# Relational graph convolution with normalized node rows and per-type edge sums

A Trainium2 kernel in Tile, and a series of changes to it. Each change is traced through the code, then its result is given.

The main loop walks edge tiles of 128 edges, two to a unit, and loads the source rows of each tile into `msgs` either by one indirect gather or, for chosen tiles, by 128 single-row DMAs queued on SP and ACT. `edge_sums` multiplies the rows by one-hot windows into a PSUM bank, and `add_sums` adds a finished unit into the ring buffer `acc`, which holds six groups of nodes plus overflow columns. When `plan.last[g]` is reached, the group's products, bias and store are queued, and its slot is prepared for group `g + SLOTS`. Row loads from `h32` are taken out of the automatic dependency tracking and are ordered by explicit semaphores: `counters` for single-row tiles and `landings` for gathers. Other accesses are ordered by tracked dependencies and by manual ones, such as those on `added`, `summed` and `latest`.

## The inputs

The reference program's inputs, by name, type and shape:

~~~text
x: float32 [12500, 256]
src: int32 [212500]
dst: int32 [212500]
edge_type_8: int32 [212500]
L0_gnn_weight: float32 [8, 256, 256]
L0_gnn_h_bias: float32 [256]
L0_gnn_loop_weight: float32 [256, 256]
~~~

## The kernel

This version passes the check below. Parts that the changes do not touch are left out, as marked.

~~~python
import dataclasses
from contextlib import ExitStack
import concourse.bass as bass
import concourse.tile as tile
from concourse import mybir
from concourse.masks import make_identity, make_lower_triangular
from concourse._compat import with_exitstack
F32 = mybir.dt.float32
BF16 = mybir.dt.bfloat16
U8 = mybir.dt.uint8
I32 = mybir.dt.int32
AF = mybir.ActivationFunctionType
ALU = mybir.AluOpType
AX = mybir.AxisListType
PSUM = bass.MemoryType.PSUM
DRAM = bass.MemoryType.DRAM
SYNC_DEP = mybir.DependencyInfo(mybir.DependencyClass.Sync, mybir.DependencyReason.DATA)
DVE = mybir.EngineType.DVE
SP = mybir.EngineType.SP
ACT = mybir.EngineType.Activation
P = 128
EPS = 1e-5
ALPHA = 0.5
XG = 4
EDGES = 272
RAW = 80
SPARE = 42
BEFORE = 32
WIDE = 336
SHIFT = 7
LASTS = 22
PLACES = 32
TURNS = 256
NEAR = 8
WIN = 22
TAPER = 1
REACH = ((0, 13), (5, 17))
GROUP = 128
SLOTS = 6
CLEARED = 3
RING = GROUP * SLOTS
MSGS = 66
AHEAD = 64
STARTED = 24
STEEP = 2
NARROW = 170
SLOPE = 5
NEXT = 24
CLOSE = 8
SINGLE = 54
PLACED = (25, 53)
CLOSING = 15
SOONER = 64
FETCH = 4
SOURCES = ((0, 28, "SP"), (28, 24, "ACT"), (52, 20, "ACT"), (72, 32, "SP"), (104, 24, "ACT"))
HOLD = 8
FAR = 40
STORE = 44
COUNTERS = 4
LANDINGS = 68
QUAD = 4
LEAD = 4
PAIR = 2
LAG = 1
BANKS = 4
DELAY = 6
REST = 3
SOON = 8
LOOPS = 3
BATCH = 4
SHARED = 3
ROWS = 6
STAGED = 10
FIRST = 4
LATE = -4
PREP = 232
LOADED = 20
EARLY = 30
HELD = 30
SETTLE = 4
ROOM = 5
SHARE = 1.15
OVERDUE = 24
REGS = 16
class Plan:
    def __init__(self, N, E):
        U = PAIR * P
# ... lines 88 to 101 left out
        s = 6.5 * (E / 4) ** 0.5 + EDGES
        lines = [(U, 0), (a, first - RAW * a)]
        last = (1.05 * a, 1.05 * (first - RAW * a) - 0.05 * E - 0.8 * EDGES + s)
        self.low = [(a * N / E, (b - s) * N / E) for a, b in [*lines, last]]
        self.high = [(a * N / E, (b + s) * N / E) for a, b in lines]
        rest = N % GROUP if N > GROUP else 0
        self.skew = GROUP - rest if rest else 0
        self.starts = [0, *range(rest, N, GROUP)] if rest else list(range(0, N, GROUP))
        self.ends = self.starts[1:] + [N]
        self.NG = len(self.starts)
        self.last = [
            min([NU - 1, *(int((e + 2 - b) / a) + 1 for a, b in self.low)]) for e in self.ends]
        self.last[-1] = NU - 1
        self.first = [
            max(0, min(int((s - WIN - 2 - b) / a) for a, b in self.high) - 1) if s else 0
            for s in self.starts]
        self.blocks = [
            [k for k in range(1, NB)
             if max(a * (RAW + P * (k - 1)) + b for a, b in self.low) <= e + NEAR
             and max(a * min(NU - 1, RAW + P * k - 1) + b for a, b in self.high) + WIN + LASTS + 2 >= s]
            for s, e in zip(self.starts[::XG], self.starts[XG::XG] + [N])]
        self.typed = min([q for q, b in enumerate(self.blocks) if b], default=len(self.blocks))
        assert XG * self.typed >= SLOTS
def general_path(tc, x, src, dst, etype, bias, out, h32, w, wl, ident):
    nc = tc.nc
    N, D = x.shape
    E = src.shape[0]
    KC = D // P
    R = w.shape[2] // D
    with tc.tile_pool(name="gd", bufs=1, space=DRAM) as gd, \
            tc.tile_pool(name="gc", bufs=1) as gc, \
            tc.tile_pool(name="gs", bufs=1) as gs, \
            tc.tile_pool(name="gp", bufs=1, space=PSUM) as gp:
        hx = gd.tile([N * R, D], F32, name="hx")
        acc = gd.tile([N + P, D], F32, name="gacc")
        before = gc.tile([P, P], F32, name="before")
        make_lower_triangular(nc, before, val=1.0, diag=False)
        spare = gc.tile([P, 1], F32, name="spare")
        nc.gpsimd.iota(spare, pattern=[[0, 1]], base=N, channel_multiplier=1,
                       allow_small_or_imprecise_dtypes=True)
        bias_bc = gc.tile([P, D], F32, name="bias_bc")
        nc.sync.dma_start(
            bias_bc, bass.AP(tensor=bias.tensor, offset=bias.offset, ap=[[0, P], [1, D]]))
        def at(a, start, n):
            return a[start : start + n] if isinstance(start, int) else a[bass.ds(start, n)]
        def nodes(d0, n):
            hr = gs.tile([P, D], F32, name="g_hr")
            nc.sync.dma_start(hr[:n], at(h32, d0, n))
            xr = gs.tile([P, D], F32, name="g_xr")
            nc.sync.dma_start(xr[:n], at(x, d0, n))
            pt = gp.tile([P, KC, P], F32, name="g_pt")
            for c in range(KC):
                nc.tensor.transpose(pt[:, c, :n], hr[:n, c * P : (c + 1) * P], ident[:n, :n])
            ht = gs.tile([P, KC, P], F32, name="g_ht")
            nc.vector.tensor_copy(ht[:, :, :n], pt[:, :, :n])
            ph = gp.tile([P, D], F32, name="g_ph")
# ... lines 158 to 162 left out
            hs = gs.tile([P, R, D], F32, name="g_hs")
            for r in range(R):
                pr = gp.tile([P, D], F32, name="g_pr")
# ... lines 166 to 172 left out
        def edges(e0, n):
            column = [[1, n], [1, 1]]
            c = {}
            for name, a in (("s", src), ("d", dst), ("t", etype)):
                i = gs.tile([P, 1], I32, name=f"g_{name}")
                nc.sync.dma_start(i[:n], at(a, e0, n).rearrange("(p q) -> p q", q=1))
                c[name] = gs.tile([P, 1], F32, name=f"g_{name}f")
                nc.vector.tensor_copy(c[name][:n], i[:n])
            row = gs.tile([P, P], I32, name="g_row")
            nc.sync.dma_start(row[:n, :n], at(dst, e0, n).unsqueeze(0).to_broadcast([n, n]))
            same = gs.tile([P, P], F32, name="g_same")
            nc.vector.tensor_copy(same[:n, :n], row[:n, :n])
            nc.vector.tensor_scalar(same[:n, :n], same[:n, :n], c["d"][:n], None, op0=ALU.is_equal)
            earlier = gs.tile([P, P], F32, name="g_earlier")
            nc.vector.tensor_mul(earlier[:n, :n], same[:n, :n], before[:n, :n])
            moved = gs.tile([P, 1], F32, name="g_moved")
            nc.vector.tensor_reduce(moved[:n], earlier[:n, :n], AX.X, ALU.max)
            away = gs.tile([P, 1], F32, name="g_away")
            nc.vector.tensor_sub(away[:n], spare[:n], c["d"][:n])
            nc.vector.tensor_mul(away[:n], away[:n], moved[:n])
            to = gs.tile([P, 1], I32, name="g_to")
            nc.vector.tensor_add(to[:n], away[:n], c["d"][:n])
            of = gs.tile([P, 1], I32, name="g_of")
            nc.vector.scalar_tensor_tensor(
                of[:n], c["s"][:n], float(R), c["t"][:n], op0=ALU.mult, op1=ALU.add)
            m = gs.tile([P, D], F32, name="g_m")
# ... lines 199 to 201 left out
            ps = gp.tile([P, D], F32, name="g_ps")
            nc.tensor.matmul(ps[:n], same[:n, :n], m[:n], start=True, stop=True)
            ss = gs.tile([P, D], F32, name="g_ss")
# ... lines 205 to 227 left out
):
    nc = tc.nc
    N, D = x.shape
    E = src.shape[0]
    R = weight.shape[0]
    KC = D // P
    C = R * WIN
# ... lines 235 to 238 left out
    NT = plan.NT
    U = PAIR * P
    NU = plan.NU
    EU = plan.EU
    NB = plan.NB
    TB, SB = (R - 1).bit_length(), SHIFT
# ... lines 245 to 248 left out
    dram = ctx.enter_context(tc.tile_pool(name="dram", bufs=1, space=DRAM))
    h32 = dram.tile([N, D], F32, name="h32")
    h32_bytes = h32.bitcast(U8).rearrange("n d -> (n d)").unsqueeze(0)
    const = ctx.enter_context(tc.tile_pool(name="const", bufs=1))
    ident = const.tile([P, P], F32, name="ident")
    eps = const.tile([P, 1], F32, name="eps")
    ones = const.tile([P, 1], F32, name="ones")
    w = const.tile([P, KC, R * D], F32, name="w")
    wl = const.tile([P, KC, D], F32, name="wl")
    low = const.tile([P, NB], F32, name="low")
    high = const.tile([P, NB], F32, name="high")
    counts = const.tile([P, NB], F32, name="counts")
    line = const.tile([P, XG * GROUP], F32, name="line")
    ones_b = const.tile([P, P], BF16, name="ones_b")
    zero = const.tile([P, 1], F32, name="zero")
    unused = const.tile([P, D], BF16, name="unused")
    later = const.tile([P, 2], F32, name="later")
    steps = const.tile([P, 2], F32, name="steps")
    middle = const.tile([P, 2], F32, name="middle")
    own = const.tile([P, 2], F32, name="own")
    rank = const.tile([P, 1], F32, name="rank")
    taper = const.tile([P, 2 * PAIR], F32, name="taper")
    flag = const.tile([1, 1], I32, name="flag")
    NK = -(-(N + plan.skew) // RING)
    wraps = const.tile([P, NK], F32, name="wraps")
    def row_of(u):
        return (0, u) if u < RAW else (1 + (u - RAW) // P, (u - RAW) % P)
    NARROWED = max(0, (row_of(NU - 1)[1] + 1 - TAPER) // PAIR * PAIR)
    def reach_of(t):
        b, half, row = place_of(t)
        return REACH[half] if b < NB - 1 or NB > 1 and row < NARROWED else (0, WIN)
    def place_of(t):
        u, i = divmod(t, PAIR)
        half = 0 if PAIR * u + 1 == NT else PAIR - 1 - i
        b, row = row_of(u)
        return b, half, row
    with ExitStack() as main:
        ring = main.enter_context(tc.tile_pool(name="ringp", bufs=1))
        acc = ring.tile([P, KC, R, RING + 2 * WIN], F32, name="acc")
        ep = main.enter_context(tc.tile_pool(name="ep", bufs=1))
        rowp = main.enter_context(tc.tile_pool(name="rowp", bufs=ROWS))
        idx = main.enter_context(tc.tile_pool(name="idx", bufs=2))
        cols = main.enter_context(tc.tile_pool(name="cols", bufs=2))
        small = main.enter_context(tc.tile_pool(name="small", bufs=4))
        msgs = main.enter_context(tc.tile_pool(name="msgs", bufs=MSGS // PAIR))
        ohs = main.enter_context(tc.tile_pool(name="ohs", bufs=2 + LEAD // QUAD))
        early = main.enter_context(tc.tile_pool(name="early", bufs=1))
        marks = main.enter_context(tc.tile_pool(name="marks", bufs=1))
        selves = main.enter_context(tc.tile_pool(name="selves", bufs=SLOTS + 1))
        types = main.enter_context(tc.tile_pool(name="types", bufs=2))
        ps_e = main.enter_context(tc.tile_pool(name="ps_e", bufs=1, space=PSUM))
        banks = [ps_e.tile([P, 512], F32, name=f"ps{i}") for i in range(BANKS)]
        ps_c = main.enter_context(tc.tile_pool(name="ps_c", bufs=1, space=PSUM))
        fixed = ps_c.tile([P, 512], F32, name="fixed")
# ... lines 303 to 305 left out
        ps_d = main.enter_context(tc.tile_pool(name="ps_d", bufs=1, space=PSUM))
        pt = ps_d.tile([P, 512], F32, name="pt")
        ps_o = main.enter_context(tc.tile_pool(name="ps_o", bufs=1, space=PSUM))
        outs = [ps_o.tile([P, 2, D], F32, name=f"po{i}") for i in range(2)]
        msg, oh, offsets, kind = {}, {}, {}, {}
        firsts, stops, loops, marked, typed, gidx, col = {}, {}, {}, {}, {}, {}, {}
        added, zeroed, listed, finished = {}, {}, set(), set()
        single, fetches, stores = {}, {SP: [], ACT: []}, []
        counters = [tc.alloc_semaphore(f"rows{i}") for i in range(COUNTERS)]
        fetched, summed = {}, {}
        landings = [tc.alloc_semaphore(f"landed{i}") for i in range(LANDINGS)]
        landed = {}
        state = {"h32": None}
        runs = {}
        def in_run(kind, i, last):
            name, count = runs.get(kind, (None, 0))
            key = f"{kind}{count}"
            if last:
                if name is not None:
                    tc.declare_fence(i.ins, group=key)
                runs[kind] = (None, count + 1)
            else:
                tc.no_tile_sem_insts.add(i.ins.name)
                tc.add_to_no_dep_group(key, i.ins)
                runs[kind] = (key, count)
            return i
        filled_in = {}
        def natural():
            return {name: ep.tile([P, WIDE + 1], I32, name=f"nat_{name}") for name in "std"}
        def fill_in(b):
            nat = filled_in[b] = natural()
            nat["spans"] = small.tile([P, 2], I32, name="spans")
# ... lines 338 to 342 left out
        def load_indices(b):
# ... lines 344 to 368 left out
            return nat
        def turned(got, cols, to):
            def turn():
                for i in range(PAIR):
# ... lines 373 to 375 left out
            return [lambda: shared(
                turn, [(2, lambda: nc.vector.tensor_copy(to(), pt[:, :U]))], wait=SETTLE)]
        def work_tile(got, name, tag, dtype=F32):
            got[name] = ep.tile(
                [P, U if tag == 3 else WIDE], dtype, tag=f"work{tag}", name=name)
            return got[name]
        def core(got, name):
            return got[name][:, BEFORE : BEFORE + EDGES]
        def kept_sources(b, got):
            def keep():
                single[b] = idx.tile([P, P], I32, name="single")
                nc.vector.tensor_single_scalar(
                    single[b], got["sf"][:, :P], float(D * 4), op=ALU.mult)
# ... lines 389 to 397 left out
        def sources(b, got):
            if b == 0:
                def copy():
                    nc.vector.tensor_copy(work_tile(got, "sf", 2)[:, :U], got["s"][:, :U])
                return [copy, *turned(
                    got, "sf", lambda: gidx.setdefault(b, idx.tile([P, U], I32, name="gidx")))]
            def rises():
                nc.vector.tensor_tensor(
                    work_tile(got, "rise", 0), got["d"][:, 1:], got["d"][:, :WIDE], op=ALU.subtract)
            def layout():
# ... lines 408 to 421 left out
                if n < P:
                    beyond = small.tile([P, 1], F32, name="beyond")
# ... lines 424 to 426 left out
            def spans():
                start, stop, n = plan.parts[b - 1]
                v = slice(got["v"], got["v"] + 1)
                apart = small.tile([P, 1], F32, name="apart")
                nc.vector.tensor_tensor(
                    apart, got["spans"][:, 1:2], got["spans"][:, 0:1], op=ALU.subtract)
                got["from_"] = small.tile([P, 1], F32, name="from_")
# ... lines 434 to 436 left out
                got["again"] = small.tile([P, 1], F32, name="again")
# ... lines 438 to 440 left out
            def stays():
                nc.vector.tensor_scalar(
                    work_tile(got, "stay", 1), got["rise"], 0.0, None, op0=ALU.is_equal)
                firsts[b] = small.tile([P, 1], F32, name="firsts")
                nc.vector.tensor_copy(firsts[b], got["d"][:, BEFORE : BEFORE + 1])
            def shifts():
                nc.vector.scalar_tensor_tensor(
                    work_tile(got, "code", 2), got["d"][:, :WIDE], got["from_"], got["stay"],
                    op0=ALU.subtract, op1=ALU.mult)
            def codes():
                nc.vector.scalar_tensor_tensor(
                    got["code"], got["code"], float(R), got["t"][:, :WIDE], op0=ALU.mult, op1=ALU.add)
            def packs():
                nc.vector.scalar_tensor_tensor(
                    packed, got["s"][:, :WIDE], float(1 << (TB + SB)), got["code"],
                    op0=ALU.mult, op1=ALU.add)
# ... lines 457 to 468 left out
            return [rises, *([layout] if fresh else []), spans, stays, shifts, codes, packs, *compacted(got, TB, SB, WIDE), unpacks,
                    *turned(got, "sf", lambda: gidx.setdefault(b, idx.tile([P, U], I32, name="gidx"))),
                    *kept_sources(b, got)]
        def last_edges(b, got):
            if b == 0:
                return []
            def selves_():
                nc.vector.tensor_tensor(
                    work_tile(got, "same", 5)[:, :EDGES], core(got, "s"), core(got, "d"),
                    op=ALU.is_equal)
            def ends():
                nc.vector.scalar_tensor_tensor(
                    work_tile(got, "end", 2)[:, :EDGES], core(got, "rise"), 1.0, got["same"][:, :EDGES],
                    op0=ALU.is_equal, op1=ALU.mult)
            def ours():
                got["ends"] = small.tile([P, 1], F32, name="number")
# ... lines 485 to 487 left out
            def moves():
                nc.vector.scalar_tensor_tensor(
                    core(got, "rise"), core(got, "d"), firsts[b], line[:, :EDGES],
                    op0=ALU.subtract, op1=ALU.subtract)
            def codes():
                nc.vector.scalar_tensor_tensor(
                    core(got, "rise"), core(got, "rise"), -2.0 * R, core(got, "t"),
                    op0=ALU.mult, op1=ALU.add)
            def packs():
                nc.vector.scalar_tensor_tensor(
                    packed[:, :EDGES], core(got, "rise"), 1.0, got["end"][:, :EDGES],
                    op0=ALU.add, op1=ALU.mult)
            def number():
                stops[b] = small.tile([P, 1], F32, name="ends")
                nc.vector.tensor_tensor(stops[b], firsts[b], got["ends"], op=ALU.add)
            def kept():
# ... lines 504 to 506 left out
                loops[b] = small.tile([P, 2, PLACES + LASTS], BF16, name="loops")
# ... lines 508 to 523 left out
        def columns(b, got):
# ... lines 525 to 527 left out
            def bases():
                if b == 0:
                    got["first"] = got["d"][:, 0:1]
                else:
                    up = small.tile([P, 1], I32, name="up")
                    nc.vector.tensor_single_scalar(
                        up, got["rest"][:, 0:1], TB, op=ALU.logical_shift_right)
                    got["first"] = small.tile([P, 1], F32, name="first")
                    nc.vector.tensor_tensor(got["first"], up, got["from_"], op=ALU.add)
                got["base"] = small.tile([P, 1], F32, name="base")
# ... lines 538 to 540 left out
            def plain():
                nc.vector.tensor_scalar(
                    work_tile(got, "col", 2)[:, :U], got["d"][:, :U], got["base"], None,
                    op0=ALU.subtract)
# ... lines 545 to 554 left out
            def plain_typed():
                nc.vector.scalar_tensor_tensor(
                    got["col"][:, :U], got["col"][:, :U], float(R), got["t"][:, :U],
                    op0=ALU.mult, op1=ALU.add)
# ... lines 559 to 563 left out
            def plain_sum():
                nc.vector.memset(counts[:, b : b + 1], 0.0)
                nc.vector.tensor_reduce(
                    counts[:RAW, b : b + 1], got["there"][:RAW, :U], AX.X, ALU.add)
            def offs():
                off = small.tile([P, 1], F32, name="off")
                nc.vector.tensor_tensor(off, got["from_"], got["base"], op=ALU.subtract)
                got["add"] = small.tile([P, PAIR], F32, name="add")
# ... lines 572 to 576 left out
            def fits():
                fit = got["fit"] = small.tile([P, 1], F32, name="fit")
# ... lines 579 to 583 left out
                far = small.tile([P, 4], F32, name="far")
# ... lines 585 to 597 left out
            def there():
                nc.vector.tensor_scalar(
                    work_tile(got, "there", 1)[:, :U], line[:, :U], got["again"], None, op0=ALU.is_ge)
            def moved():
                work_tile(got, "col", 2)
                for i, (h, _, _) in enumerate(halves):
                    nc.vector.tensor_scalar(
                        got["col"][:, h], got["rest"][:, h], got["add"][:, i : i + 1], 0.0,
                        op0=ALU.add, op1=ALU.max)
            def to():
                for i, (h, _, n) in enumerate(halves):
                    nc.vector.scalar_tensor_tensor(
# ... lines 610 to 612 left out
                        op0=ALU.is_le, op1=ALU.mult)
            def final():
                nc.vector.tensor_tensor(
                    got["col"][:, :U], got["col"][:, :U], got["there"][:, :U], op=ALU.mult)
            def valid():
                got["valid"] = small.tile([P, 1], F32, name="valid")
# ... lines 619 to 626 left out
            if b == 0:
                return [
                    *kept_sources(b, got), bases, plain, plain_from, plain_to, plain_typed, plain_final, plain_sum, *turned(
                        got, "col", lambda: col.setdefault(b, cols.tile([P, U], F32, name="cols")))]
            return [bases, offs, fits, there, moved, to, final, valid, all_,
                    *turned(got, "col", lambda: col.setdefault(b, cols.tile([P, U], F32, name="cols")))]
        def places(b, got):
            def wraps_():
                got["wrapped"] = small.tile([P, NK], F32, name="wrapped")
                nc.vector.tensor_scalar(
                    got["wrapped"], wraps, got["base"][:, 0:1], None, op0=ALU.is_lt)
            def turns():
                got["turns"] = small.tile([P, 1], F32, name="turns")
                nc.vector.tensor_reduce(got["turns"], got["wrapped"], AX.X, ALU.add)
            def position():
                got["pos"] = small.tile([P, 1], F32, name="pos")
# ... lines 643 to 646 left out
            def turn():
                nc.tensor.transpose(pt[0:1, :P], got["pos"], ident)
            def keep():
                place[b] = small.tile([1, P], I32, name="offs")
                nc.vector.tensor_copy(place[b], pt[0:1, :P])
            return [wraps_, turns, position, lambda: shared(turn, [(2, keep)], wait=SETTLE)]
        def verdict(got):
            def count():
                got["count"] = small.tile([P, 1], F32, name="count")
                nc.vector.tensor_reduce(got["count"], counts, AX.X, ALU.add)
            def total():
                nc.tensor.matmul(pt[0:1, 0:1], got["count"], ones, start=True, stop=True)
            def differs():
                nc.vector.tensor_scalar(flag, pt[0:1, 0:1], float(E), None, op0=ALU.not_equal)
            def compare():
                shared(total, [(2, differs)], wait=SETTLE)
# ... lines 663 to 665 left out
        done = {"norm": 0, "weights": False, "late": [], "tile": None, "free": 0, "step": False}
        def shared(first, then, ready=lambda: True, wait=0):
            if done["tile"] is None:
                first()
                for _, f in then:
                    f()
                return
            jobs.append((first, list(then), ready, done["tile"] + wait, done["step"]))
        def advance(t):
            if active:
# ... lines 676 to 696 left out
        def held():
            return any(j[-1] for j in active) or any(j[-1] for j in jobs)
# ... lines 699 to 709 left out
        def rows_of(a, i):
            d, k, n = pieces[i]
            return a[d : d + k * n].rearrange("(k p) d -> p k d", p=n)
        bunch = []
        def moments(rows_, n, then, begun=None):
            if not bunch:
                bunch.append(small.tile([P, 2 * BATCH, 6], F32, name="stats") if begun is None else begun)
# ... lines 717 to 725 left out
            bunch.append(([], n, then))
        def moments_by_scalar(stats, rows_, first):
            n = len(rows_)
            slots = stats[:, first : first + n, :]
# ... lines 730 to 738 left out
        def close():
# ... lines 740 to 746 left out
            both = small.tile([P, 2 * BATCH, 3], F32, name="both")
            nc.vector.tensor_tensor(both[:, :k, :], halves[:, :, 0, :], halves[:, :, 1, :], op=ALU.add)
            spread = small.tile([P, 2 * BATCH], F32, name="spread")
# ... lines 750 to 754 left out
            rstd = small.tile([P, 2 * BATCH], F32, name="rstd")
            nc.scalar.activation(rstd[:, :k], spread[:, :k], AF.Sqrt, bias=eps, scale=1.0 / (D * scale**2))
            shift = small.tile([P, 2 * BATCH], F32, name="shift")
# ... lines 758 to 769 left out
        def load_rows(i):
            if i < len(pieces):
                _, k, n = pieces[i]
                j = i % STAGED - ROWS
                if j < 0:
                    xts[i] = rowp.tile([P, XG, D], F32, tag="rows", name="xt")
# ... lines 776 to 786 left out
        def room(t):
            both = msgs.tile([P, PAIR, D], F32, name="msg")
            for i in range(PAIR):
                msg[t + i] = both[:, i, :]
        def in_turn(t):
            return t % SINGLE in PLACED
        def filled(t):
            _, half, _ = place_of(t)
            return min(P, EU - half * P) if t // PAIR == NU - 1 and NB > 1 else P
        def single_rows(t):
            return ((t in (NT - 1, NT - CLOSING) or in_turn(t) and t + 2 * NEAR < NT)
                    and state["h32"] is not None and t // QUAD * QUAD >= state["h32"] + LATE + AHEAD)
        def begin_fetch(t):
            if t not in msg:
                room(t - t % PAIR)
            fetched[t] = len(fetched)
            for r, n, name in SOURCES:
                engine = SP if name == "SP" else ACT
                fetches[engine].append((
                    done["tile"] + HOLD,
                    lambda r=r, n=n, engine=engine: load_sources(t, r, n, engine)))
        def gather(t):
            if t % PAIR == 0 and t not in msg:
                room(t)
            if t % QUAD:
                kind[t] = kind[t - 1]
            else:
                kind[t] = "h" if state["h32"] is not None and t >= state["h32"] + LATE else "x"
            table = {"h": h32, "x": x}[kind[t]]
            b, i, u = place_of(t)
            if single_rows(t) and t not in fetched and t - done["tile"] >= FAR:
                begin_fetch(t)
            if t in fetched:
                return
            at = i * P + u
            n = filled(t)
            of = direct[:, i : i + 1] if t < PAIR else gidx[b][:, at : at + 1]
            i = nc.gpsimd.indirect_dma_start(
                out=msg[t][:n], out_offset=None, in_=table[:, :],
                in_offset=bass.IndirectOffsetOnAxis(ap=of[:n], axis=0))
            if kind[t] == "h":
                n = landed[t] = len(landed)
                i.then_inc(landings[n % LANDINGS], 16)
                tc.no_tile_sem_insts.add(i.ins.name)
                tc.add_to_no_dep_group(f"landed{t}", i.ins)
            if "unit" in latest:
                tc.add_manual_dep(
                    i.ins, latest["unit"], SYNC_DEP, reason="no faster than the sums")
        def goal(t):
            lead = max(NEXT, AHEAD - max(0, t - NARROW) // SLOPE)
            lead = min(lead, max(CLOSE, (NT - t) // SLOPE))
            return min(t + lead + 1, STARTED + STEEP * (t // PAIR * PAIR))
        def load_sources(t, r0, count, engine):
            b, _, u = place_of(t)
            _, vals = nc.values_load_multi_w_load_instructions(
                single[b][u : u + 1, r0 : r0 + count], engines=[engine],
                min_val=0, max_val=(N - 1) * D * 4,
                skip_runtime_bounds_check_because="clamped to the table where they are computed")
            queue = {SP: nc.sync, ACT: nc.scalar}[engine]
            k = fetched[t]
            def fetch_row(i, v):
                j = queue.dma_start(
                    msg[t][r0 + i : r0 + i + 1, :].bitcast(U8), h32_bytes[:, bass.ds(v, D * 4)])
                j.then_inc(counters[k % COUNTERS], 16)
                tc.no_tile_sem_insts.add(j.ins.name)
                tc.add_to_no_dep_group(f"rows{t}", j.ins)
                if i == 0 and k >= COUNTERS:
                    tc.add_manual_dep(
                        j.ins, summed[k - COUNTERS], SYNC_DEP, reason="counter is at rest")
            for i, v in reversed(list(enumerate(vals))):
                fetches[engine].insert(0, (0, lambda i=i, v=v: fetch_row(i, v)))
        def fetch(n):
            for list_ in fetches.values():
                for _ in range(n):
                    if list_ and list_[0][0] <= done["tile"]:
                        list_.pop(0)[1]()
        def onehots(t):
            n = min(QUAD, NT - t)
            o = ohs.tile([P, QUAD // PAIR, PAIR, C], F32, tag="oh", name="oh")
# ... lines 866 to 876 left out
            for i in range(n):
                oh[t + i] = o[:, i // PAIR, place_of(t + i)[1], :]
                made[t + i] = j.ins.name
        def load_offsets(u0):
            n = min(REGS, NU - u0)
            b, q = row_of(u0)
            _, vals = nc.values_load_multi_w_load_instructions(
                place[b][0:1, q : q + n], engines=[DVE], min_val=0, max_val=RING - 1,
                skip_runtime_bounds_check_because="clamped to the ring where it is computed")
            for i, v in enumerate(vals):
                offsets[u0 + i] = v
        def edge_sums(t):
            m, o = msg.pop(t), oh.pop(t)
            if t % PAIR == 0:
                bank = banks[t // PAIR % BANKS]
                sums["ps"] = bank[:, : KC * R * WIN].rearrange("p (c k) -> p c k", c=KC)
            ps = sums["ps"]
            i = t % PAIR
            b, half, _ = place_of(t)
            first, width = (R * n for n in reach_of(t))
            end = t == NT - 1 or i == PAIR - 1
            free = added.get(t // PAIR - BANKS)
            if i == 0 and free is not None and latest["pe"] is not None:
                tc.add_manual_dep(latest["pe"], free.name, SYNC_DEP, reason="bank is free")
            if i == 0 and latest["pe"] is not None:
                tc.add_manual_dep(latest["pe"], made[t], SYNC_DEP, reason="one-hots are made")
            if t in fetched:
                k = fetched[t]
                j = nc.tensor.wait_ge(counters[k % COUNTERS], 16 * P * (k // COUNTERS + 1))
                tc.declare_fence(j.ins, group=f"rows{t}")
            used = filled(t)
            for c in range(KC):
                j = nc.tensor.matmul(
                    ps[:, c, first : first + width], m[:used, c * P : (c + 1) * P], o[:used, :width],
                    start=(i == 0 and c == 0), stop=(end and c == KC - 1), skip_group_check=True)
                if t in landed and c == 0:
                    n = landed[t]
                    j.wait_op(landings[n % LANDINGS], 16 * (n // LANDINGS + 1), "sem-ge")
                    tc.declare_no_dep(
                        j.ins, group=f"landed{t}", reason="waits for the landing by count")
                    tc.declare_fence(j.ins, group=f"landed{t}")
                else:
                    in_run("sums", j, end and (c == KC - 1 or t == NT - 1))
            latest["pe"] = j.ins
            if end:
                latest["unit"] = j.ins.name
            if t in fetched:
                summed[fetched[t]] = j.ins.name
            return ps
        sums = {}
        latest, made = {"pe": None}, {}
        order = RING + WIN
        def add_sums(u, ps):
# ... lines 930 to 937 left out
            for c in [slice(0, KC)] if u < NU - 1 else [slice(c, c + 1) for c in range(KC)]:
# ... lines 939 to 943 left out
                for j in empty:
                    tc.add_manual_dep(i.ins, j.name, SYNC_DEP, reason="columns are empty")
        def slot(g):
            return (plan.starts[g] + plan.skew) % RING, plan.ends[g] - plan.starts[g]
        def clear(g):
            s0, n = slot(g)
            a = acc[:, :, :, s0 : s0 + n].rearrange("p c r d -> p (c r) d")
            i = nc.scalar.activation(a, zero.unsqueeze(2).to_broadcast([P, KC * R, n]), AF.Copy)
            zeroed[g, "slot"] = i.ins
        def turn_nodes(g, pool):
# ... lines 954 to 960 left out
            def keep():
                got["self", g] = pool.tile([P, KC, GROUP], F32, name="self_t")
                nc.vector.tensor_copy(got["self", g][:, :, :n], pst[:, :, :n])
# ... lines 964 to 977 left out
            def write():
                for r in range(R):
                    writes.append((g, 0.42, lambda r=r: own(r)))
            shared(turn, [(2, write), (2, keep)], lambda: q in typed)
        def mark(q):
            while any(b not in listed for b in plan.blocks[q]):
                step()
            marked[q] = []
            for k, b in enumerate(plan.blocks[q]):
                m = marks.tile([P, 2, XG * GROUP], BF16, tag=f"mark{k}", name="mark")
                for i, edge in enumerate((firsts[b], stops[b])):
                    in_run("marks", nc.vector.tensor_scalar(
                        m[:, i, :], line, edge, float(-plan.starts[XG * q]),
                        op0=ALU.subtract, op1=ALU.is_ge), b == plan.blocks[q][-1] and i == 1)
                marked[q].append((b, m))
        def find_types(q):
            def find():
                parts = [(b, m, i) for b, m in marked.pop(q) for i in range(2)]
                for b, m, i in parts:
                    in_run("types", nc.tensor.matmul(
                        pt[: PLACES + LASTS], loops[b][:, i, :], m[:, i, :],
                        start=(b, m, i) == parts[0], stop=(b, m, i) == parts[-1]),
                        (b, m, i) == parts[-1])
            def kinds_of():
                of = marks.tile([P, 2, XG * GROUP], BF16, tag="mark0", name="of")
                nc.vector.tensor_tensor(
                    of[:LASTS, 0, :].rearrange("p (h n) -> p h n", n=TURNS),
                    pt[PLACES : PLACES + LASTS, :].rearrange("p (h n) -> p h n", n=TURNS),
                    line[PLACES : PLACES + LASTS, :TURNS].unsqueeze(1).to_broadcast(
                        [LASTS, XG * GROUP // TURNS, TURNS]), op=ALU.is_equal)
                nc.vector.tensor_tensor(
                    of[:LASTS, 1, :], of[:LASTS, 0, :], pt[:LASTS, :], op=ALU.mult)
                marked[q] = of[:LASTS, 1, :]
            shared(find, [(2, kinds_of)])
            def spread():
                nc.tensor.matmul(pt, ones_b[:LASTS], marked.pop(q), start=True, stop=True)
            def types_of():
                typed[q] = types.tile([P, XG * GROUP], BF16, name="types")
                nc.vector.tensor_copy(typed[q], pt)
            shared(spread, [(1, types_of)], lambda: q in marked, wait=SETTLE)
        got = {}
        def shorts(q):
            return int(plan.ends[XG * q] - plan.starts[XG * q] < P)
        def load_groups(name, table, q):
            if XG * q >= plan.NG:
                return
            groups = list(range(XG * q, min(plan.NG, XG * (q + 1))))
            rows_ = got[name, q] = rowp.tile([P, XG, D], F32, tag="rows", name=f"{name}r")
            short = shorts(q)
            for g in groups[:short]:
                n = plan.ends[g] - plan.starts[g]
                nc.sync.dma_start(rows_[:n, g % XG, :], table[plan.starts[g] : plan.ends[g]])
            if groups[short:]:
                nc.sync.dma_start(
                    rows_[:, short : len(groups), :],
                    table[plan.starts[groups[short]] : plan.ends[groups[-1]]].rearrange(
                        "(k p) d -> p k d", p=P))
        def group_ahead(g):
            q, k = divmod(g, XG)
            def load(q):
                load_groups("x", x, q)
                if q < plan.typed:
                    load_groups("h", h32, q)
            work = []
            if g == 0:
                work.append((0.0, lambda: load(0)))
            if q < plan.typed:
                def turned_nodes():
                    turn, keep, _ = turn_nodes(g, early)
                    shared(turn, [(2, keep)])
                work.append((0.4, turned_nodes))
            if k == XG - 2:
                work.append((0.0, lambda: load(q + 1)))
            return work
        def wrap(g):
            i = nc.vector.tensor_add(
                acc[:, :, :, 0:WIN], acc[:, :, :, 0:WIN], acc[:, :, :, RING : RING + WIN])
            tc.add_manual_dep(i.ins, added[plan.last[g]].name, SYNC_DEP, reason="sums complete")
            nc.vector.memset(acc[:, :, :, RING : RING + WIN], 0.0)
        def behind(i):
            tc.add_manual_dep(i.ins, latest["unit"], SYNC_DEP, reason="behind the last edges")
        def group_work(g):
            d0 = plan.starts[g]
            s0, n = slot(g)
            first_dep = set()
            final = plan.NG - 1 if plan.NG > SLOTS + 1 else None
            def biased(g):
                q, k = divmod(g, XG)
# ... lines 1066 to 1068 left out
            def product(r, c, g=g):
# ... lines 1070 to 1084 left out
                if (r, c) == (R, 0) and g < 2:
                    tc.add_manual_dep(i.ins, done["bias"], SYNC_DEP, reason="one engine at a time")
                if r < R and c not in first_dep:
                    first_dep.update(range(KC) if g != final else [c])
                    of = added[plan.last[g]] if g != final else added[plan.last[g], c]
                    tc.add_manual_dep(i.ins, of.name, SYNC_DEP, reason="sums complete")
            def finish():
# ... lines 1092 to 1105 left out
                elif k == XG - 1:
                    first = plan.starts[XG * q + shorts(q)]
                    to, of = out[first : d0 + n].rearrange("(k p) d -> p k d", p=P), rows_[:, shorts(q) :, :]
                    stores.append((done["tile"] + STORE, lambda: nc.sync.dma_start(to, of)))
                b = g + SLOTS
                q, k = divmod(b, XG)
                if b < plan.NG:
                    if q < plan.typed:
                        clear(b)
                    else:
                        begin(b)
                if q + 1 >= plan.typed and XG * (q + 1) < plan.NG:
                    if k == max(XG // 4, SLOTS - XG * q):
                        load_groups("h", h32, q + 1)
                    if k == XG - 2 + (q + 1 == plan.typed):
                        mark(q + 1)
                    if k == XG - 1:
                        find_types(q + 1)
            def last():
                done["late"].append((done["tile"] + REST, finish))
            def sooner(g):
                return final is not None and g > final - LOOPS
            if sooner(g + PAIR) and g + PAIR <= final:
                ended = finish
                def finish():
# ... lines 1131 to 1144 left out
        with tc.manual_schedule():
            load = prepare(0)
            direct = const.tile([P, PAIR], I32, name="direct")
# ... lines 1148 to 1153 left out
            iota_i = marks.tile([P, XG * GROUP], I32, tag="mark0", name="iota_i")
            nc.gpsimd.iota(iota_i, pattern=[[1, XG * GROUP]], base=0, channel_multiplier=0)
            tid = small.tile([P, NB], I32, name="tid")
# ... lines 1157 to 1172 left out
            for bound, lines in ((low, plan.low), (high, plan.high)):
                whole = small.tile([P, NB], I32, name="whole")
                f = small.tile([P, NB], F32, name="bound_f")
                nc.vector.tensor_scalar(f, tid, *lines[0], op0=ALU.mult, op1=ALU.add)
                for a, b in lines[1:]:
                    other = small.tile([P, NB], F32, name="bound_o")
# ... lines 1179 to 1188 left out
            wide = small.tile([P, 1], F32, name="wide")
# ... lines 1190 to 1211 left out
            def load_weights():
                bias_in = got["bias"] = rowp.tile([P, XG, D], F32, tag="rows", name="biasr")[:, 0, :]
# ... lines 1214 to 1233 left out
            def blocks_ahead(t):
                for b in range(1, NB):
                    if b == NB - 1 > 1 and t == PAIR * (RAW + P * (b - 1)) - PREP - SOONER:
                        fill_in(b)
                    if t == max(0, PAIR * (RAW + P * (b - 1)) - PREP):
                        for k, f in enumerate(prepare(b) if b > 1 else ahead):
                            if b > 1 or k:
                                background.append((t + ((LOADED if b > 1 else EARLY) + k if k else 0), f))
                        background.sort(key=lambda a: a[0])
            begun = {}
            def raw(t, n):
                return [t + i for i in range(n) if kind.get(t + i) == "x"]
# ... lines 1246 to 1251 left out
            def begin_batch(t):
                ts = raw(t, 2 * BATCH)
                if len(ts) == 2 * BATCH and not begun:
                    begun[t] = small.tile([P, 2 * BATCH, 6], F32, name="stats")
# ... lines 1256 to 1278 left out
            for t in range(NT):
                done["tile"] = t
                if t + FAR >= gathered and single_rows(t + FAR):
                    begin_fetch(t + FAR)
                while gathered < min(NT, goal(t)):
                    gather(gathered)
                    gathered += 1
                while t < NT - HELD and stores and stores[0][0] <= t:
                    stores.pop(0)[1]()
                fetch(FETCH)
                blocks_ahead(t)
                credit = min(0.0, credit) + SHARE - (0.52 if t % PAIR else 0.0)
                for f in after:
                    f()
# ... lines 1293 to 1339 left out
                if t % PAIR == PAIR - 1 or t == NT - 1:
                    waiting.append((t // PAIR, ps))
                while waiting and (len(waiting) > LAG or t >= NT - SOON * PAIR):
                    u, ps = waiting.pop(0)
                    add_sums(u, ps)
                    while (next_group < plan.NG and plan.last[next_group] <= u
                           and (done["weights"] or (NT <= 400 and done["norm"] == len(pieces)))):
                        g = next_group
                        while background and NT <= 400:
                            step()
                        until = PAIR * (plan.first[g + SLOTS] - 3) - REST if g + SLOTS < plan.NG else NT - 1
                        ready = t + max(0, min(DELAY, NT - 1 - t - 2 * DELAY))
                        if g >= plan.NG - SOON:
                            ready = t
                        until = max(ready, min(until, ready + int(GROUP / plan.rate * PAIR)))
                        if g >= plan.NG - SOON:
                            until = min(until, ready + DELAY)
                        if g and g % SLOTS == 0:
                            wrap(g)
                        work = [] if g else group_ahead(0)
                        work += group_work(g)
                        if g + 1 < plan.NG:
                            work[-8:-8] = group_ahead(g + 1)
                        for c, f in work:
                            queue.append((ready, until, c, f))
                        next_group += 1
                if t >= NT - SOON * PAIR:
                    issue(t)
            while background:
# ... lines 1369 to 1383 left out
_INS = ['x', 'src', 'dst', 'edge_type_8', 'L0_gnn_weight', 'L0_gnn_h_bias', 'L0_gnn_loop_weight']
def kernel(**inputs):
# ... lines 1386 to 1392 left out
    for name in _INS:
        a = _np.ascontiguousarray(inputs[name])
        arrays[f"in_{name}_dram"] = a
        args.append(nc.dram_tensor(f"in_{name}_dram", a.shape, _mybir.dt.from_np(a.dtype), kind="ExternalInput").ap())
    shape = tuple(inputs["x"].shape)
    args.append(nc.dram_tensor("out_0_dram", shape, _mybir.dt.float32, kind="ExternalOutput").ap())
# ... lines 1399 to 1403 left out
~~~

## The check

Each version is built for the chip and then run in the instruction-level simulator with its race detector on. The run must end, and the outputs must be finite and agree with the reference within bounds. A version can fail by a data race (a PSUM bank conflict among them), a semaphore race, a deadlock, NaN or inf, wrong values, a read of memory that it has not written, or a refusal by the build. The simulator fills memory that was never written with NaN and refuses most reads of bytes that still belong to an earlier tile. Tile gives a tile its slot at its first write; tiles of one tag take their slots in the order in which the code first writes them, while other ready work may be reordered; a deadlock over slots is found when the kernel is built.

## Change 1, to the kernel above

~~~diff
--- before.py
+++ after.py
@@ -50,13 +50,19 @@
 SINGLE = 54
 PLACED = (25, 53)
 CLOSING = 15
+SPLIT = {
+    9: (124, ((124, 4, "SP"),)),
+    7: (96, ((96, 16, "SP"), (112, 16, "ACT"))),
+    5: (92, ((92, 16, "SP"), (108, 20, "ACT"))),
+    3: (64, ((64, 32, "SP"), (96, 32, "ACT"))),
+}
 SOONER = 64
 FETCH = 4
 SOURCES = ((0, 28, "SP"), (28, 24, "ACT"), (52, 20, "ACT"), (72, 32, "SP"), (104, 24, "ACT"))
 HOLD = 8
 FAR = 40
 STORE = 44
-COUNTERS = 4
+COUNTERS = 8
 LANDINGS = 68
 QUAD = 4
 LEAD = 4
@@ -313,6 +319,7 @@
         single, fetches, stores = {}, {SP: [], ACT: []}, []
         counters = [tc.alloc_semaphore(f"rows{i}") for i in range(COUNTERS)]
         fetched, summed = {}, {}
+        counted = [0] * COUNTERS
         landings = [tc.alloc_semaphore(f"landed{i}") for i in range(LANDINGS)]
         landed = {}
         state = {"h32": None}
@@ -794,13 +801,13 @@
             _, half, _ = place_of(t)
             return min(P, EU - half * P) if t // PAIR == NU - 1 and NB > 1 else P
         def single_rows(t):
-            return ((t in (NT - 1, NT - CLOSING) or in_turn(t) and t + 2 * NEAR < NT)
+            return ((t in (NT - 1, NT - CLOSING) or NT - t in SPLIT or in_turn(t) and t + 2 * NEAR < NT)
                     and state["h32"] is not None and t // QUAD * QUAD >= state["h32"] + LATE + AHEAD)
         def begin_fetch(t):
             if t not in msg:
                 room(t - t % PAIR)
             fetched[t] = len(fetched)
-            for r, n, name in SOURCES:
+            for r, n, name in SPLIT.get(NT - t, (0, SOURCES))[1]:
                 engine = SP if name == "SP" else ACT
                 fetches[engine].append((
                     done["tile"] + HOLD,
@@ -816,10 +823,12 @@
             b, i, u = place_of(t)
             if single_rows(t) and t not in fetched and t - done["tile"] >= FAR:
                 begin_fetch(t)
-            if t in fetched:
-                return
             at = i * P + u
             n = filled(t)
+            if t in fetched:
+                n = SPLIT.get(NT - t, (0, SOURCES))[0]
+            if not n:
+                return
             of = direct[:, i : i + 1] if t < PAIR else gidx[b][:, at : at + 1]
             i = nc.gpsimd.indirect_dma_start(
                 out=msg[t][:n], out_offset=None, in_=table[:, :],
@@ -901,8 +910,9 @@
             if i == 0 and latest["pe"] is not None:
                 tc.add_manual_dep(latest["pe"], made[t], SYNC_DEP, reason="one-hots are made")
             if t in fetched:
-                k = fetched[t]
-                j = nc.tensor.wait_ge(counters[k % COUNTERS], 16 * P * (k // COUNTERS + 1))
+                k = fetched[t] % COUNTERS
+                counted[k] += 16 * sum(n for _, n, _ in SPLIT.get(NT - t, (0, SOURCES))[1])
+                j = nc.tensor.wait_ge(counters[k], counted[k])
                 tc.declare_fence(j.ins, group=f"rows{t}")
             used = filled(t)
             for c in range(KC):
@@ -1285,7 +1295,7 @@
                     gathered += 1
                 while t < NT - HELD and stores and stores[0][0] <= t:
                     stores.pop(0)[1]()
-                fetch(FETCH)
+                fetch(FETCH if t < NT - FAR else 2 * FETCH)
                 blocks_ahead(t)
                 credit = min(0.0, credit) + SHARE - (0.52 if t % PAIR else 0.0)
                 for f in after:
~~~

This change loads four tiles near the end partly by indirect gather and partly by single-row DMAs listed in `SPLIT`, doubles the row semaphores, keeps running wait values in `counted`, and raises the late fetch rate. Two things are to be checked: whether `counted` equals the increments each `counters` semaphore receives before `edge_sums` reads, and whether every split tile's row DMAs are issued before its wait.

`begin_fetch` numbers tiles in tile order and `edge_sums` takes them in that order, so the users of one `counters` semaphore come as `counted` adds them. Each row DMA adds 16. The splits issue 4, 32, 36 and 64 rows, which makes steps of 64, 512, 576 and 1024, against 2048 with `SOURCES`. The first row of each source waits on `summed[k - COUNTERS]`, so a later user cannot raise the semaphore early. `gather` writes the remaining 124, 96, 92 and 64 rows, and the `c == 0` matmul waits for them on `landings`. Counts and rows agree.

The fullest ACT list would have an in-turn tile at `NT - 17`, eligible at `NT - 49`. It and `NT - 15`, `NT - 7`, `NT - 5`, `NT - 3`, `NT - 1` would bring 71, 71, 17, 21, 33 and 71 entries. Nine calls pop 36, and from `NT - 40` each call pops 8. The last four tiles would then be complete at `NT - 25`, `NT - 23`, `NT - 18` and `NT - 10`. SP carries fewer; `NT - 9` would be complete at `NT - 29`. Every wait follows its DMAs.

Verdict: it passes the check.

Result: the version passed the check.

## Change 2, to the kernel above

~~~diff
--- before.py
+++ after.py
@@ -45,14 +45,17 @@
 STEEP = 2
 NARROW = 170
 SLOPE = 5
+ENDING = 2
 NEXT = 24
 CLOSE = 8
-SINGLE = 54
-PLACED = (25, 53)
-CLOSING = 15
+SINGLE = 24
+EARLIER = 26
+DENSE = 421
 SOONER = 64
 FETCH = 4
-SOURCES = ((0, 28, "SP"), (28, 24, "ACT"), (52, 20, "ACT"), (72, 32, "SP"), (104, 24, "ACT"))
+SOURCES = (
+    ((0, 32, "SP"), (32, 32, "ACT"), (64, 32, "SP"), (96, 32, "ACT")),
+    ((0, 28, "SP"), (28, 24, "ACT"), (52, 20, "ACT"), (72, 32, "SP"), (104, 24, "ACT")))
 HOLD = 8
 FAR = 40
 STORE = 44
@@ -789,18 +792,20 @@
             for i in range(PAIR):
                 msg[t + i] = both[:, i, :]
         def in_turn(t):
-            return t % SINGLE in PLACED
+            if t < DENSE:
+                return (DENSE - t) % EARLIER == 0
+            return (t - DENSE) % SINGLE == 0
         def filled(t):
             _, half, _ = place_of(t)
             return min(P, EU - half * P) if t // PAIR == NU - 1 and NB > 1 else P
         def single_rows(t):
-            return ((t in (NT - 1, NT - CLOSING) or in_turn(t) and t + 2 * NEAR < NT)
+            return ((t == NT - 1 or in_turn(t) and t + 2 * NEAR < NT)
                     and state["h32"] is not None and t // QUAD * QUAD >= state["h32"] + LATE + AHEAD)
         def begin_fetch(t):
             if t not in msg:
                 room(t - t % PAIR)
             fetched[t] = len(fetched)
-            for r, n, name in SOURCES:
+            for r, n, name in SOURCES[t < DENSE or (t - DENSE) // SINGLE % 2]:
                 engine = SP if name == "SP" else ACT
                 fetches[engine].append((
                     done["tile"] + HOLD,
@@ -834,7 +839,7 @@
                     i.ins, latest["unit"], SYNC_DEP, reason="no faster than the sums")
         def goal(t):
             lead = max(NEXT, AHEAD - max(0, t - NARROW) // SLOPE)
-            lead = min(lead, max(CLOSE, (NT - t) // SLOPE))
+            lead = min(lead, max(CLOSE, (NT - t) // ENDING))
             return min(t + lead + 1, STARTED + STEEP * (t // PAIR * PAIR))
         def load_sources(t, r0, count, engine):
             b, _, u = place_of(t)
@@ -845,8 +850,9 @@
             queue = {SP: nc.sync, ACT: nc.scalar}[engine]
             k = fetched[t]
             def fetch_row(i, v):
+                to = msg[t][r0 + i : r0 + i + 1, :].bitcast(U8).rearrange("p (c b) -> p c b", c=KC)
                 j = queue.dma_start(
-                    msg[t][r0 + i : r0 + i + 1, :].bitcast(U8), h32_bytes[:, bass.ds(v, D * 4)])
+                    to[:, ::-1, :], h32_bytes[:, bass.ds(v, D * 4)].rearrange("p (c b) -> p c b", c=KC))
                 j.then_inc(counters[k % COUNTERS], 16)
                 tc.no_tile_sem_insts.add(j.ins.name)
                 tc.add_to_no_dep_group(f"rows{t}", j.ins)
@@ -1052,7 +1058,7 @@
         def wrap(g):
             i = nc.vector.tensor_add(
                 acc[:, :, :, 0:WIN], acc[:, :, :, 0:WIN], acc[:, :, :, RING : RING + WIN])
-            tc.add_manual_dep(i.ins, added[plan.last[g]].name, SYNC_DEP, reason="sums complete")
+            tc.add_manual_dep(i.ins, added[plan.last[g - 1]].name, SYNC_DEP, reason="sums complete")
             nc.vector.memset(acc[:, :, :, RING : RING + WIN], 0.0)
         def behind(i):
             tc.add_manual_dep(i.ins, latest["unit"], SYNC_DEP, reason="behind the last edges")
@@ -1350,12 +1356,12 @@
                         until = PAIR * (plan.first[g + SLOTS] - 3) - REST if g + SLOTS < plan.NG else NT - 1
                         ready = t + max(0, min(DELAY, NT - 1 - t - 2 * DELAY))
                         if g >= plan.NG - SOON:
-                            ready = t
+                            ready = t + (g < plan.NG - 1)
                         until = max(ready, min(until, ready + int(GROUP / plan.rate * PAIR)))
                         if g >= plan.NG - SOON:
                             until = min(until, ready + DELAY)
-                        if g and g % SLOTS == 0:
-                            wrap(g)
+                        if g + 1 < plan.NG and (g + 1) % SLOTS == 0:
+                            wrap(g + 1)
                         work = [] if g else group_ahead(0)
                         work += group_work(g)
                         if g + 1 < plan.NG:
~~~

This change respaces the single-row tiles, alternates two source splits, reverses the column blocks in `fetch_row`, lengthens the late gather lead, and moves `wrap` one group earlier. Two things are to be checked: whether all sums into `acc[:, :, :, RING : RING + WIN]` for that turn precede `wrap`, and whether `edge_sums` reads each column block of `msg[t]` where the loads put it.

`load_offsets` bounds an offset by `RING - 1`, so a window reaches the columns from `RING` only when it starts in the last `WIN` columns of the ring. Those columns lie in the slot of group `g` with `(g + 1) % SLOTS == 0`, so each unit that adds to the overflow also adds to that group. `wrap(g + 1)` depends on `added[plan.last[g]]`, the unit on which the products of group `g` themselves depend. The overflow sums precede the wrap, and this place holds.

`outs` holds two `[P, 2, D]` F32 tiles beside six PSUM tiles of one bank each, so `D` is at most 256; with `KC` = 2, a row is 1024 bytes, split into two blocks of 512. `fetch_row` writes `to[:, ::-1, :]` from unreversed source blocks, so columns 128 to 255 of `h32` land in columns 0 to 127 of `msg[t]`, and the other half lands above. `edge_sums` still reads `m[:used, c * P : (c + 1) * P]`: for `c` = 0 it takes features 128 to 255 and adds them into `ps[:, 0, ...]`. The gathered tile of the same pair puts features 0 to 127 there. Every tile in `fetched` swaps its halves, so the sums are finite but wrong.

Verdict: it gives wrong values.

Result: the version gave wrong values.

~~~text
output 0 (12500, 256): relative error 1.635e-01 (under 2e-2 is asked for); farthest at (7106, 68): -4.836798667907715 for 11.149572372436523
~~~

## Change 3, on top of change 1

~~~diff
--- before.py
+++ after.py
@@ -823,12 +823,10 @@
             b, i, u = place_of(t)
             if single_rows(t) and t not in fetched and t - done["tile"] >= FAR:
                 begin_fetch(t)
+            if t in fetched:
+                return
             at = i * P + u
             n = filled(t)
-            if t in fetched:
-                n = SPLIT.get(NT - t, (0, SOURCES))[0]
-            if not n:
-                return
             of = direct[:, i : i + 1] if t < PAIR else gidx[b][:, at : at + 1]
             i = nc.gpsimd.indirect_dma_start(
                 out=msg[t][:n], out_offset=None, in_=table[:, :],
~~~

This change makes `gather` return for any tile in `fetched` before it issues an indirect DMA, while `SPLIT` still lists that tile's single-row ranges. Two things are to be checked: whether each wait on `counters` matches the row DMAs issued for its tile, and whether every row of `msg[t]` up to `filled(t)` is written before the matmuls in `edge_sums` read it.

`counted[k]` grows by 16 times the rows that `SPLIT` lists: 64 for tile `NT - 9`, then 512, 576 and 1024 for `NT - 7`, `NT - 5` and `NT - 3`. `begin_fetch` queues exactly those 4, 32, 36 and 64 row DMAs, each of which adds 16. The waits match their DMAs and pass, so this place holds.

The row DMAs of tile `NT - 9` write rows 124 to 127 of `msg[t]`. Rows 0 to 123 were the share of `indirect_dma_start`, and `if t in fetched:` now returns before it. `filled(t)` is 128 for this tile, because it lies before unit `NU - 1`, so the first matmul reads `m[:used, c * P : (c + 1) * P]` over all 128 rows. The pair `both` comes from `msgs`, which has `MSGS // PAIR` = 33 slots that all the pairs share. Its slot therefore still holds an earlier pair in those rows of this half, and the matmul reads bytes that belong to that earlier `msg` tile. `NT - 9` is the first split tile, so it is met first. On a chip the matmul would add stale messages.

Verdict: it reads memory that it has not written, or goes out of bounds.

Result: the version read memory that it had not written, or went out of bounds.

~~~text
RuntimeError: Attempt to read data for sbuf tensor msg_37149 (id: 1901) accessed memory that's potentially conflicting with
  - msg_35677 (line 795, id: 1848)
~~~

## Change 4, to the kernel above

~~~diff
--- before.py
+++ after.py
@@ -845,8 +845,9 @@
             queue = {SP: nc.sync, ACT: nc.scalar}[engine]
             k = fetched[t]
             def fetch_row(i, v):
+                to = msg[t][r0 + i : r0 + i + 1, :].bitcast(U8).rearrange("p (c b) -> p c b", c=KC)
                 j = queue.dma_start(
-                    msg[t][r0 + i : r0 + i + 1, :].bitcast(U8), h32_bytes[:, bass.ds(v, D * 4)])
+                    to[:, ::-1, :], h32_bytes[:, bass.ds(v, D * 4)].rearrange("p (c b) -> p c b", c=KC))
                 j.then_inc(counters[k % COUNTERS], 16)
                 tc.no_tile_sem_insts.add(j.ins.name)
                 tc.add_to_no_dep_group(f"rows{t}", j.ins)
~~~

This change splits each row DMA in `fetch_row` into `KC` column blocks and writes them to `msg[t]` in reverse block order. Two things are to be checked: whether the reversed transfer still covers the whole row and raises its `counters` semaphore by 16, and whether the block that `edge_sums` reads for each `c` is the block of `h32` that belongs to it.

Take `KC` = 2, the most for which the `[P, 2, D]` tiles in `outs` fit in PSUM. `to` views one row of `msg[t]` as two blocks of 512 bytes, and the source slice of `D * 4` = 1024 bytes is viewed the same way. Reversing the block index names each destination block once, so all 1024 bytes are written. It is still one `dma_start` with `then_inc(counters[k % COUNTERS], 16)`, so 128 rows raise the semaphore by 2048, as `16 * P * (k // COUNTERS + 1)` expects. Coverage and count hold.

Only the destination is reversed. Source block 0, features 0 to 127, goes to columns 128 to 255 of `msg[t]`, and source block 1 goes to columns 0 to 127. In `edge_sums`, the matmul for `c` reads `m[:used, c * P : (c + 1) * P]` and writes `ps[:, c, ...]`, with no regard to how the tile was loaded. For `c` = 0 a tile in `fetched` gives features 128 to 255, while a gathered tile, whose whole row arrives in order, gives features 0 to 127 to the same accumulation. Each single-row tile, `NT - 1` among them, adds its halves to the wrong feature blocks, and the output is wrong.

Verdict: it gives wrong values.

Result: the version gave wrong values.

~~~text
output 0 (12500, 256): relative error 1.565e-01 (under 2e-2 is asked for); farthest at (11776, 58): 13.50662899017334 for -2.638603925704956
~~~

## Change 5, to the kernel above

~~~diff
--- before.py
+++ after.py
@@ -45,11 +45,12 @@
 STEEP = 2
 NARROW = 170
 SLOPE = 5
+ENDING = 2
 NEXT = 24
 CLOSE = 8
-SINGLE = 54
-PLACED = (25, 53)
-CLOSING = 15
+SINGLE = 50
+EARLIER = 26
+DENSE = 423
 SOONER = 64
 FETCH = 4
 SOURCES = ((0, 28, "SP"), (28, 24, "ACT"), (52, 20, "ACT"), (72, 32, "SP"), (104, 24, "ACT"))
@@ -789,12 +790,14 @@
             for i in range(PAIR):
                 msg[t + i] = both[:, i, :]
         def in_turn(t):
-            return t % SINGLE in PLACED
+            if t < DENSE:
+                return (DENSE - t) % EARLIER == 0
+            return (t - DENSE) % SINGLE in (0, SINGLE // 2 - 1)
         def filled(t):
             _, half, _ = place_of(t)
             return min(P, EU - half * P) if t // PAIR == NU - 1 and NB > 1 else P
         def single_rows(t):
-            return ((t in (NT - 1, NT - CLOSING) or in_turn(t) and t + 2 * NEAR < NT)
+            return ((t == NT - 1 or in_turn(t) and t + 2 * NEAR < NT)
                     and state["h32"] is not None and t // QUAD * QUAD >= state["h32"] + LATE + AHEAD)
         def begin_fetch(t):
             if t not in msg:
@@ -834,7 +837,7 @@
                     i.ins, latest["unit"], SYNC_DEP, reason="no faster than the sums")
         def goal(t):
             lead = max(NEXT, AHEAD - max(0, t - NARROW) // SLOPE)
-            lead = min(lead, max(CLOSE, (NT - t) // SLOPE))
+            lead = min(lead, max(CLOSE, (NT - t) // ENDING))
             return min(t + lead + 1, STARTED + STEEP * (t // PAIR * PAIR))
         def load_sources(t, r0, count, engine):
             b, _, u = place_of(t)
@@ -1052,7 +1055,7 @@
         def wrap(g):
             i = nc.vector.tensor_add(
                 acc[:, :, :, 0:WIN], acc[:, :, :, 0:WIN], acc[:, :, :, RING : RING + WIN])
-            tc.add_manual_dep(i.ins, added[plan.last[g]].name, SYNC_DEP, reason="sums complete")
+            tc.add_manual_dep(i.ins, added[plan.last[g - 1]].name, SYNC_DEP, reason="sums complete")
             nc.vector.memset(acc[:, :, :, RING : RING + WIN], 0.0)
         def behind(i):
             tc.add_manual_dep(i.ins, latest["unit"], SYNC_DEP, reason="behind the last edges")
@@ -1350,12 +1353,12 @@
                         until = PAIR * (plan.first[g + SLOTS] - 3) - REST if g + SLOTS < plan.NG else NT - 1
                         ready = t + max(0, min(DELAY, NT - 1 - t - 2 * DELAY))
                         if g >= plan.NG - SOON:
-                            ready = t
+                            ready = t + (g < plan.NG - 1)
                         until = max(ready, min(until, ready + int(GROUP / plan.rate * PAIR)))
                         if g >= plan.NG - SOON:
                             until = min(until, ready + DELAY)
-                        if g and g % SLOTS == 0:
-                            wrap(g)
+                        if g + 1 < plan.NG and (g + 1) % SLOTS == 0:
+                            wrap(g + 1)
                         work = [] if g else group_ahead(0)
                         work += group_work(g)
                         if g + 1 < plan.NG:
~~~

This change respaces the single-row tiles, lengthens the late gather lead, delays the last groups' work by one tile except the final one, and calls `wrap` one group earlier. Two things are to be checked: whether every sum into `acc[:, :, :, RING : RING + WIN]` for that turn is done by `added[plan.last[g - 1]]`, and whether each single-row tile's DMAs are issued before its `counters` wait.

`load_offsets` bounds offsets by `RING - 1`, so a window `WIN` columns wide reaches `RING` only if it starts in the ring's last slot. When `(g + 1) % SLOTS == 0` that slot is group `g`, so every unit that adds to the overflow also adds to group `g`. `wrap(g + 1)` waits on `added[plan.last[g]]`, which the products of group `g` wait on too. It is called before group `g + 1` is taken up, whose products read columns 0 to 21. The overflow is complete when it is folded. Group `g + 1 - SLOTS` prepares those columns in `finish`, which is due before unit `plan.first[g + 1]`, so the fold comes after that too.

Tiles come at 423 - 26i and 423 + 50i, the latter also plus 24: all odd, so `half` is 0 as `single[b]` needs, and at least 24 apart. Each is begun at least `FAR` = 40 tiles ahead and is eligible at least 32 ahead. ACT gets 71 entries and SP 62, and 18 calls of 4 pop 72, which ends at least 15 tiles ahead of the wait. If an in-turn tile is `NT - 17`, its 71 and the 71 of `NT - 1` take 36 calls from `NT - 49`, ending at `NT - 14`. The DMAs precede every wait.

Verdict: it passes the check.

Result: the version passed the check.

## Change 6, on top of change 5

~~~diff
--- before.py
+++ after.py
@@ -48,12 +48,14 @@
 ENDING = 2
 NEXT = 24
 CLOSE = 8
-SINGLE = 50
+SINGLE = 24
 EARLIER = 26
-DENSE = 423
+DENSE = 421
 SOONER = 64
 FETCH = 4
-SOURCES = ((0, 28, "SP"), (28, 24, "ACT"), (52, 20, "ACT"), (72, 32, "SP"), (104, 24, "ACT"))
+SOURCES = (
+    ((0, 32, "SP"), (32, 32, "ACT"), (64, 32, "SP"), (96, 32, "ACT")),
+    ((0, 28, "SP"), (28, 24, "ACT"), (52, 20, "ACT"), (72, 32, "SP"), (104, 24, "ACT")))
 HOLD = 8
 FAR = 40
 STORE = 44
@@ -792,7 +794,7 @@
         def in_turn(t):
             if t < DENSE:
                 return (DENSE - t) % EARLIER == 0
-            return (t - DENSE) % SINGLE in (0, SINGLE // 2 - 1)
+            return (t - DENSE) % SINGLE == 0
         def filled(t):
             _, half, _ = place_of(t)
             return min(P, EU - half * P) if t // PAIR == NU - 1 and NB > 1 else P
@@ -803,7 +805,7 @@
             if t not in msg:
                 room(t - t % PAIR)
             fetched[t] = len(fetched)
-            for r, n, name in SOURCES:
+            for r, n, name in SOURCES[t < DENSE or (t - DENSE) // SINGLE % 2]:
                 engine = SP if name == "SP" else ACT
                 fetches[engine].append((
                     done["tile"] + HOLD,
@@ -848,8 +850,9 @@
             queue = {SP: nc.sync, ACT: nc.scalar}[engine]
             k = fetched[t]
             def fetch_row(i, v):
+                to = msg[t][r0 + i : r0 + i + 1, :].bitcast(U8).rearrange("p (c b) -> p c b", c=KC)
                 j = queue.dma_start(
-                    msg[t][r0 + i : r0 + i + 1, :].bitcast(U8), h32_bytes[:, bass.ds(v, D * 4)])
+                    to[:, ::-1, :], h32_bytes[:, bass.ds(v, D * 4)].rearrange("p (c b) -> p c b", c=KC))
                 j.then_inc(counters[k % COUNTERS], 16)
                 tc.no_tile_sem_insts.add(j.ins.name)
                 tc.add_to_no_dep_group(f"rows{t}", j.ins)
@@ -909,8 +912,9 @@
                 tc.declare_fence(j.ins, group=f"rows{t}")
             used = filled(t)
             for c in range(KC):
+                at = (KC - 1 - c if t in fetched else c) * P
                 j = nc.tensor.matmul(
-                    ps[:, c, first : first + width], m[:used, c * P : (c + 1) * P], o[:used, :width],
+                    ps[:, c, first : first + width], m[:used, at : at + P], o[:used, :width],
                     start=(i == 0 and c == 0), stop=(end and c == KC - 1), skip_group_check=True)
                 if t in landed and c == 0:
                     n = landed[t]
~~~

This change starts single-row tiles every 24 tiles from `DENSE`, alternates two source splits, reverses the column blocks in `fetch_row`, and picks the matmul's `msg` columns by membership in `fetched`. Two things are to be checked: whether `at` selects the block belonging to `c` for both kinds of tile, and whether all `P` row DMAs of each tile are issued before its `counters` wait.

In `fetch_row`, source block `c` of a row lands in block `KC - 1 - c` of `msg[t]`. For a tile in `fetched`, `at` is `(1 - c) * P`, so the matmul for `c` = 0 reads columns 128 to 255, where features 0 to 127 lie. A gathered row arrives in order, and there `at` is `c * P`. No tile mixes the two: `gather` returns for a tile in `fetched`, and the loop begins a fetch only where `t + FAR >= gathered`, before that tile is gathered. Each block meets its `c`.

Both tuples in `SOURCES` cover rows 0 to 127, so each tile raises its semaphore by 2048 as the wait expects. From 421 the tiles are 24 apart, and below it 26. ACT gets 66 or 71 entries per tile and SP 66 or 62, while 24 calls of 4 pop 96. A tile eligible 32 ahead is issued at least 15 ahead. At the end, an in-turn tile at `NT - 17` and tile `NT - 1` would bring at most 142 entries to a list, 36 calls from `NT - 49`, done by `NT - 14`. All rows are issued before their waits.

Verdict: it passes the check.

Result: the version passed the check.

## Change 7, on top of change 5

~~~diff
--- before.py
+++ after.py
@@ -1055,7 +1055,7 @@
         def wrap(g):
             i = nc.vector.tensor_add(
                 acc[:, :, :, 0:WIN], acc[:, :, :, 0:WIN], acc[:, :, :, RING : RING + WIN])
-            tc.add_manual_dep(i.ins, added[plan.last[g - 1]].name, SYNC_DEP, reason="sums complete")
+            tc.add_manual_dep(i.ins, added[plan.last[g]].name, SYNC_DEP, reason="sums complete")
             nc.vector.memset(acc[:, :, :, RING : RING + WIN], 0.0)
         def behind(i):
             tc.add_manual_dep(i.ins, latest["unit"], SYNC_DEP, reason="behind the last edges")
@@ -1357,8 +1357,8 @@
                         until = max(ready, min(until, ready + int(GROUP / plan.rate * PAIR)))
                         if g >= plan.NG - SOON:
                             until = min(until, ready + DELAY)
-                        if g + 1 < plan.NG and (g + 1) % SLOTS == 0:
-                            wrap(g + 1)
+                        if g and g % SLOTS == 0:
+                            wrap(g)
                         work = [] if g else group_ahead(0)
                         work += group_work(g)
                         if g + 1 < plan.NG:
~~~

This change calls `wrap(g)` when group `g` itself is taken up, instead of one group earlier, and makes it depend on `added[plan.last[g]]`. Two things are to be checked: whether the overflow columns reach `acc[:, :, :, 0:WIN]` before group `g`'s products read them, and whether the memset of `acc[:, :, :, RING : RING + WIN]` precedes every sum of the next turn there.

For `g` above 0 with `g % SLOTS == 0`, `slot(g)` starts at column 0, so the products of group `g` read columns 0 to 127. Overflow sums come from windows that start in the last `WIN` columns of the ring, the slot of group `g - 1`, so their units end by `plan.last[g - 1]`, which does not exceed `plan.last[g]`. `wrap(g)` waits on `added[plan.last[g]]` and is called before `group_work(g)` builds any product. Writer and readers share columns 0 to 21 of `acc`, so the fold is ordered before the reads. The first place holds.

The next turn reaches the overflow only from windows that start in the last `WIN` columns before `plan.starts[g + SLOTS]`. Such a window also covers nodes of group `g + SLOTS`, so its unit is not before `plan.first[g + SLOTS]`. The work of group `g` is due by `PAIR * (plan.first[g + SLOTS] - 3) - REST`, because its `finish` prepares the slot for group `g + SLOTS`. `wrap(g)`, with its memset, is issued before that work is even queued. The memset therefore comes ahead of the next turn's sums in the overflow, and none is erased.

Verdict: it passes the check.

Result: the version passed the check.
